# A change to a kernel

A Trainium2 kernel in raw Bass. Each change is traced through the code before it is run; then its result is given, and at the end why.

## The inputs

From the reference program:

~~~python
kernel_name = 'mk_seq_preln_d1_jaxref_r8_60f580'
_drawn_inputs = setup_inputs
def setup_inputs(seed: int=0):
    np.random.seed(seed)
    _w = jnp.asarray
    def _L0_attn_setup():
        import jax, jax.numpy as jnp
        import numpy as np
        DIM = 128
        H = 16
        HD = DIM // H
        BS = 64
        SPARSITY = 0.95
        SCALE = HD ** (-0.5)
        key = jax.random.key(seed)
        k1, k2, k3 = jax.random.split(key, 3)
        B, N = (2, 256)
        x = jax.random.normal(k1, (B, N, DIM), jnp.float32)
        qkv_w = jax.random.normal(k2, (3 * DIM, DIM), jnp.float32) * DIM ** (-0.5)
        proj_w = jax.random.normal(k3, (DIM, DIM), jnp.float32) * DIM ** (-0.5)
        proj_b = jnp.zeros((DIM,), jnp.float32)
        return {'x': x, 'qkv_w': qkv_w, 'proj_w': proj_w, 'proj_b': proj_b}
    _L0_attn_in = _L0_attn_setup()
    def _L0_ffn_setup():
        import jax, jax.numpy as jnp
        import numpy as np
        B, S, D, H, E, K = (4, 256, 128, 512, 4, 2)
        key = jax.random.key(seed)
        ks = jax.random.split(key, 7)
        s1 = 1.0 / np.sqrt(D)
        s2 = 1.0 / np.sqrt(H)
        return {'x': jax.random.normal(ks[0], (B, S, D), jnp.float32), 'w1': jax.random.uniform(ks[1], (E, D, H), jnp.float32, -s1, s1), 'b1': jax.random.uniform(ks[2], (E, H), jnp.float32, -s1, s1), 'w2': jax.random.uniform(ks[3], (E, H, D), jnp.float32, -s2, s2), 'b2': jax.random.uniform(ks[4], (E, D), jnp.float32, -s2, s2), 'wr': jax.random.uniform(ks[5], (D, E), jnp.float32, -s1, s1), 'br': jax.random.uniform(ks[6], (E,), jnp.float32, -s1, s1)}
    _L0_ffn_in = _L0_ffn_setup()
    _d = {'L0_attn_x': _L0_attn_in['x'], 'L0_attn_qkv_w': _L0_attn_in['qkv_w'], 'L0_attn_proj_w': _L0_attn_in['proj_w'], 'L0_attn_proj_b': _L0_attn_in['proj_b'], 'L0_ffn_w1': _L0_ffn_in['w1'], 'L0_ffn_b1': _L0_ffn_in['b1'], 'L0_ffn_w2': _L0_ffn_in['w2'], 'L0_ffn_b2': _L0_ffn_in['b2'], 'L0_ffn_wr': _L0_ffn_in['wr'], 'L0_ffn_br': _L0_ffn_in['br']}
    _x0 = _d['L0_attn_x']
    _d['L0_attn_x'] = jax.random.normal(jax.random.fold_in(jax.random.key(seed), 1), (16, 512, 128), dtype=_x0.dtype)
    del _x0
    return _d
def setup_inputs(seed=0):
    import zlib
    import numpy as np
    out = dict(_drawn_inputs(seed))
    spreads = {'L0_attn_proj_b': (0.0, 0.1)}
    factors = {}
    for name, (base, spread) in spreads.items():
        noise = np.random.default_rng([zlib.crc32(name.encode()), seed]).standard_normal(out[name].shape)
        drawn = base * np.exp(spread * noise) if base else spread * noise
        out[name] = jnp.asarray(drawn.astype(out[name].dtype))
    for name, factor in factors.items():
        out[name] = (out[name] * factor).astype(out[name].dtype)
    return out
~~~

## The kernel

This version passes the check below. Parts that the changes do not touch are left out, as marked.

~~~python
from contextlib import ExitStack
import numpy as np
import concourse.bass as bass
from concourse import mybir
F32 = mybir.dt.float32
F32R = mybir.dt.float32r
BF16 = mybir.dt.bfloat16
U32 = mybir.dt.uint32
U16 = mybir.dt.uint16
ALU = mybir.AluOpType
ACT = mybir.ActivationFunctionType
AXX = mybir.AxisListType.X
P = 128
B, N, D = 16, 512, 128
H = 16
HD = D // H
BS = 64
M = N // BS
T = N // P
SCALE = HD ** -0.5
EPS = 1e-5
E, HID = 4, 512
C = HID // P
QUADS = 4
HQ = H // QUADS
HH = H // 2
HALF = M // 2
KEYS = 2 * BS
# ... lines 29 to 32 left out
ROW = 3 * BS
# ... lines 34 to 39 stand in the diff
    def next(self, *use):
        self.at[use] = len(self.at) + 1
        return self.at[use] - 1
# ... lines 43 to 48 left out
def layer(nc, x, wqkv_t, wproj_t, proj_b, w1, b1_t, w2, b2, wr, br, ident, head_sum,
          head_one, block_rank, row_mine, row_base, expert_before, expert_rows, own_block, head_mask,
          query_rows, key_rows, out):
    with ExitStack() as ctx:
        def sb(name, shape, dt=F32):
            return ctx.enter_context(nc.sbuf_tensor(name, shape, dt))
# ... lines 55 to 60 left out
        wproj = sb("wproj", [P, D])
# ... lines 62 to 67 left out
        idn = sb("idn", [P, P])
# ... lines 69 to 74 left out
        neg_half = sb("neg_half", [P, T])
# ... lines 76 to 78 left out
        mT = sb("mT", [P, E])
        NX, N2, NG = 3, 3, E
        xs = [sb(f"xs{i}", [P, T, D]) for i in range(NX)]
        x2 = [sb(f"x2{i}", [P, T, D]) for i in range(N2)]
        stats = sb("stats", [P, T, 6])
        mv = sb("mv", [P, T, 2])
        veps = sb("veps", [P, T])
        rstd = sb("rstd", [P, T])
# ... lines 87 to 93 left out
        vals = [sb(f"vals{i}", [P, M, KEYS]) for i in range(2)]
# ... lines 95 to 102 left out
        crank = sb("crank", [P, M])
# ... lines 104 to 116 stand in the diff
        mv2 = sb("mv2", [P, T, 2])
        veps2 = sb("veps2", [P, T])
        rstd2 = sb("rstd2", [P, T])
# ... lines 120 to 124 left out
        level, before = sb("level", [P, T, E, E]), sb("before", [P, T, E, E])
# ... lines 126 to 135 left out
        own = sb("own", [P, M, M])
# ... lines 137 to 143 stand in the diff
        gbh = gbh[0:M * M, :]
        qrows, krows, gbias = hid[0:M * M, 8, :], hid[0:M * M, 9, :], hid[0:M * M, 11, 0:P]
# ... lines 146 to 152 left out
        o_ps = ps("o_ps", [P, HQ, P])
        v_ps = ps("v_ps", [P, N])
        a_ps = ps("a_ps", [P, N])
        y_ps = ps("y_ps", [P, N])
# ... lines 157 to 164 left out
        bank_a, bank_v, bank_y = (Bank(sem(f"{n}_full"), sem(f"{n}_free")) for n in "avy")
        banks = {"a": (bank_a, a_ps), "v": (bank_v, v_ps), "y": (bank_y, y_ps)}
        dve_set, bias_hidden, bias_mask, experts_added, w1_copied, w1_split = (
            sem(n) for n in ("dve_set", "bias_hidden", "bias_mask", "experts_added", "w1_copied", "w1_split"))
        constant_out = sem("constant_out")
        mean_done, rstd_done, xpb_done, xn_done, xnhi_done = (
            sem(n) for n in ("mean_done", "rstd_done", "xpb_done", "xn_done", "xnhi_done"))
# ... lines 172 to 174 left out
        scored, blockmaxed, shifted, exped, weighted_done = (
            sem(n) for n in ("scored", "blockmaxed", "shifted", "exped", "weighted_done"))
        o_copied, o_turned, att_done, k_high = sem("o_copied"), sem("o_turned"), sem("att_done"), sem("k_high")
        mean2_done, rstd2_done, xn2_done, split_hi, split_lo = (
            sem(n) for n in ("mean2_done", "rstd2_done", "xn2_done", "split_hi", "split_lo"))
        logits_less, gexp_done, up_full, gelued = (
            sem(n) for n in ("logits_less", "gexp_done", "up_full", "gelued"))
# ... lines 182 to 188 stand in the diff
            return k % C if k < UP_SPREAD else 2 + k % 2
# ... lines 190 to 204 left out
        stages = (2, 3, 4, 5)
# ... lines 206 to 211 left out
        def heads_of(ap):
            return ap.rearrange("p (h o) -> p h o", o=1)
        def block_ap(ap):
# ... lines 215 to 220 stand in the diff
                pe.matmul(dst, left_hi, right_lo, start=False, stop=False)
                return pe.matmul(dst, left_lo, right_hi, start=False, stop=True)
            def columns(b, use, src):
                was = bank_a.next(use, b)
                if was:
                    pe.wait_ge(bank_a.free, was)
# ... lines 227 to 229 left out
            def a_columns(b):
                pe.wait_ge(xn_done, b + 1)
                columns(b, "xnT", xn)
# ... lines 233 to 240 left out
            def a_products(b):
                was = bank_a.next("products", b)
                pe.wait_ge(bank_a.free, was)
                pe.wait_ge(qk_done, b + 1)
                pe.matmul(a_ps[:, 0:M * M], hsum[:], qk[:].rearrange("p m n -> p (m n)"),
                          start=True, stop=True).then_inc(bank_a.full, 1)
            def scores(b, m):
# ... lines 248 to 254 left out
                if m < 2 and b >= 2:
                    pe.wait_ge(gelued, UPS * (b - 2) + (UP_SPREAD if m == 0 else UPS))
                elif u >= 2:
                    pe.wait_ge(exped, u - 1)
                for g in range(QUADS):
                    queries = qdiag[m // HALF][:, g, :, m % HALF * BS:(m % HALF + 1) * BS]
                    ins = pe.matmul(s_ps[i][:, g * HQ * BS:(g + 1) * HQ * BS].rearrange("p (h s) -> p h s", s=BS), keys[j][:, m, g, :],
                                    queries, start=g % 2 == 0, stop=False, skip_group_check=True)
# ... lines 263 to 275 stand in the diff
                pe.wait_ge(bank_v.free, was)
                for k in range(2):
                    ins = pe.transpose(v_ps[:, k * P // 2:(k + 1) * P // 2].bitcast(BF16), rmax[m % 2][:, k, :], idn16[:])
                ins.then_inc(bank_v.full, 1)
            def shift(b, m):
                i = m % 2
                pe.wait_ge(bank_v.free, bank_v.at["max", b, m])
# ... lines 283 to 287 left out
                ins.then_inc(shifted, 1)
# ... lines 289 to 315 stand in the diff
            def c_route(b, tiles):
                if tiles[0] == 0:
                    was = bank_a.next("route", b)
                    pe.wait_ge(bank_a.free, was)
# ... lines 320 to 323 left out
            def c_up(b, k):
                e, c, i = k // C, k % C, up_bank(k)
# ... lines 326 to 333 stand in the diff
                    pe.wait_ge(gelued, UPS * b)
# ... lines 335 to 338 left out
            def c_down(b, n, bank="y"):
                (of, dst), e, c = banks[bank], n // C, n % C
                if c == 0:
                    was = of.next("down", b, e)
# ... lines 343 to 348 left out
            def c_gates(b):
                was = bank_a.next("gate", b)
                pe.wait_ge(gate_done, b + 1)
                pe.wait_ge(bank_a.free, was)
                pe.transpose(a_ps[0:E * T, 0:P], gate[:].rearrange("p e t -> p (e t)"), idn[:]).then_inc(bank_a.full, 1)
# ... lines 354 to 361 left out
            def bias_out():
                was = bank_y.next("bias_out", 0)
# ... lines 364 to 368 left out
                ins.then_inc(bank_y.full, 1)
            def bias_sum():
                was = bank_y.next("bias_sum", 0)
                pe.wait_ge(bank_y.free, was)
# ... lines 373 to 379 stand in the diff
                pe.wait_ge(sel_out[0], 16)
                pe.wait_ge(bank_y.free, len(bank_y.at))
                for _ in range(times):
                    pe.matmul(y_ps[:, 0:3 * D], wqkvhi[:, 0:D], wqkvhi[:], start=True, stop=True)
            def begin(b):
# ... lines 385 to 390 stand in the diff
            project(0, "k", "y")
            project(0, "v", "v")
# ... lines 393 to 398 left out
            project(1, "q")
            a_products(1)
# ... lines 401 to 423 stand in the diff
                    if m in (3, 5, 7):
                        o_columns(b, (m - 3) // 2)
                    if m in (4, 6):
                        o_project(b, (m - 4) // 2)
                    if ahead and m in stages[:3]:
# ... lines 429 to 464 stand in the diff
                for n in range(C * e, C * (e + 1)):
                    c_down(b, n, bank)
# ... lines 467 to 490 left out
        def vector(v):
# ... lines 492 to 504 left out
            def rows(src, m_v, rs, dst, done):
# ... lines 506 to 508 left out
            def a_stats(b):
                v.wait_ge(x_in[b % NX], 16 * times(b, NX))
# ... lines 511 to 517 stand in the diff
                v.wait_ge(xnhi_done, b + 1)
                v.tensor_tensor(xnlo[:], a_ps[:], xnhi[:].bitcast(F32), ALU.subtract).then_inc(bank_a.free, 1)
            def a_q_sum(b):
                v.wait_ge(bank_a.full, bank_a.at["q", b])
                return step(v.tensor_reduce(qsum[:], block_ap(a_ps[:]), AXX, ALU.add))
            def a_q_parts(b):
                if b >= 1:
                    v.wait_ge(q_out, 2 * 16 * b)
                v.wait_ge(dve_step, step(v.tensor_copy(qhi, a_ps[:])))
                v.tensor_tensor(qlo, a_ps[:], qhi.bitcast(F32), ALU.subtract).then_inc(bank_a.free, 1)
            def a_k_low(b):
                kview = block_ap(a_ps[:])
                v.wait_ge(k_high, b + 1)
                total = step(v.tensor_reduce(ksum[:], kview, AXX, ALU.add))
                v.tensor_tensor(stage[:, :, 0, :], kview, stage[:, :, 1, :].bitcast(F32), ALU.subtract).then_inc(bank_a.free, 1)
                return total
# ... lines 534 to 544 left out
            def a_qk(total):
                v.wait_ge(dve_step, total)
                v.tensor_tensor(qk[:], heads_of(qsum[:]).broadcast_to([P, M, M]),
                                ksum[:].rearrange("p (o n) -> p o n", o=1).broadcast_to([P, M, M]),
                                ALU.mult).then_inc(qk_done, 1)
# ... lines 550 to 574 left out
            def row_max(b, m):
                u = b * M + m
                v.wait_ge(bank_v.full, bank_v.at["max", b, m])
                if u >= 2:
                    v.wait_ge(shifted, u - 1)
                v.tensor_reduce(nmax[m % 2][:].rearrange("h (b c) -> h b c", b=2),
# ... lines 581 to 607 stand in the diff
                v.wait_ge(bank_a.full, bank_a.at["v", min(b + 2, B - 1)])
                if b == B - 1:
                    v.wait_ge(up_full, UPS * b)
                v.tensor_copy(xn2hi[:], xn2T[:]).then_inc(split_hi, 1)
            def c_route(b):
                v.wait_ge(bank_a.full, bank_a.at["route", b])
                v.tensor_tensor(logit[:], a_ps[:, 0:T * E].rearrange("p (t e) -> p t e", e=E),
                                brs[:].rearrange("p (o e) -> p o e", o=1).broadcast_to([P, T, E]), ALU.add).then_inc(bank_a.free, 1)
            def c_logits(b):
# ... lines 617 to 640 left out
            def c_gates_turned(b):
                v.wait_ge(bank_a.full, bank_a.at["gate", b])
                if b >= 1:
                    v.wait_ge(gates_out, 16 * b)
                v.tensor_copy(gateT[:], a_ps[0:E * T, 0:P]).then_inc(bank_a.free, 1)
# ... lines 646 to 668 left out
            def bias_out():
                v.wait_ge(bank_y.full, bank_y.at["bias_out", 0])
                v.tensor_tensor(cexp, y_ps[0:E, 0:D], b2s, ALU.add).then_inc(bank_y.free, 1)
            def bias_sum():
                v.wait_ge(bank_y.full, bank_y.at["bias_sum", 0])
                v.tensor_tensor(mexp, y_ps[0:E, 0:D], cexp, ALU.subtract).then_inc(bank_y.free, 1)
                v.wait_ge(bank_y.free, bank_y.at["bias_sum", 0])
                v.tensor_tensor(mexp, mexp, b2s, ALU.add).then_inc(experts_added, 1)
            v.memset(hone[:], 0.0).then_inc(dve_set, 1)
# ... lines 678 to 687 stand in the diff
            v.tensor_copy(wqkvhi[:], wqkv[:]).then_inc(dve_set, 1)
            v.wait_ge(dve_set, WQKV_HI)
            v.tensor_tensor(wqkvlo[:], wqkv[:], wqkvhi[:].bitcast(F32), ALU.subtract).then_inc(dve_set, 1)
# ... lines 691 to 698 left out
            tied = a_select(0)
            v.tensor_copy(idn16[:], idn[:]).then_inc(dve_set, 1)
# ... lines 701 to 704 left out
            a_qk(total)
            a_q_parts(1)
# ... lines 707 to 721 stand in the diff
                    if m in (4, 6):
                        o_project(b, (m - 4) // 2)
# ... lines 724 to 729 left out
                    if ahead and m == 2:
                        q_total = a_q_sum(b + 1)
                        a_q_parts(b + 1)
                    if ahead and m == 3:
                        k_total = a_k_low(b + 1)
# ... lines 735 to 763 stand in the diff
            c_gated(b - 1, 0)
            c_route(b)
            ranked = c_logits(b)
# ... lines 767 to 781 left out
        def scalar(act):
            def a_columns(b):
                act.wait_ge(bank_a.full, bank_a.at["xnT", b])
                if b >= 3:
                    act.wait_ge(up_full, UPS * (b - 2))
                act.copy(xnhi[:], a_ps[:]).then_inc(xnhi_done, 1)
            def a_v(b, bank="a"):
                of, src = banks[bank]
# ... lines 790 to 793 left out
                act.copy(stage[:, :, 2, :].bitcast(F32), block_ap(src[:])).then_inc(of.free, 1)
            def a_k_high(b):
                act.wait_ge(bank_a.full, bank_a.at["k", b])
                act.wait_ge(table_out, 16 * b)
# ... lines 798 to 807 stand in the diff
                if u >= 2:
                    act.wait_ge(weighted_done, u - 1)
                act.activation(prob[m % 2][:].rearrange("p h s -> p (h s)"), s_ps[m % 2][:], ACT.Exp,
                               scale=SCALE).then_inc(exped, 1)
# ... lines 812 to 826 stand in the diff
                    act.wait_ge(split_hi, b)
                    act.wait_ge(split_lo, b)
                    act.wait_ge(bank_a.full, bank_a.at["route", b - 1])
                act.copy(xn2T[:], a_ps[:]).then_inc(bank_a.free, 1)
            def c_logits(b):
                act.wait_ge(logits_less, b + 1)
# ... lines 833 to 838 stand in the diff
                    of = bank_of("down", b - 1, k // C)
                    act.wait_ge(of.full, of.at["down", b - 1, k // C])
                act.activation(hid[:, k, :], up_ps[up_bank(k)], ACT.Gelu, bias=b1s[:, k:k + 1]).then_inc(gelued, 1)
            a_columns(0)
            a_v(0, "v")
            a_columns(1)
            a_v(1, "v")
# ... lines 846 to 882 stand in the diff
            for k in range(UPS):
                c_up(B - 1, k)
        def pool(g):
            inverses = 0
            def inverse(b, m_v, ve, rs, mean_of, done):
# ... lines 888 to 893 left out
            def a_rows(b):
                i = b % NX
                g.wait_ge(xn_done, b + 1)
                g.tensor_tensor(xs[i][:], xs[i][:], projb[:].rearrange("p (o d) -> p o d", o=1).broadcast_to([P, T, D]),
                                ALU.add).then_inc(xpb_done, 1)
# ... lines 899 to 908 left out
            def c_split(b):
                g.wait_ge(split_hi, b + 1)
                g.tensor_tensor(xn2lo[:], xn2T[:], xn2hi[:].bitcast(F32), ALU.subtract).then_inc(split_lo, 1)
# ... lines 912 to 927 left out
            g.wait_ge(dve_set, NEG_HALF)
# ... lines 929 to 932 left out
            a_rows(0)
# ... lines 934 to 959 stand in the diff
                c_sum(b - 1, e)
            for e in range(1, E):
                c_sum(b, e)
        def sync(s):
# ... lines 964 to 970 stand in the diff
                    s.dma_start(dst if isinstance(dst, bass.AP) else dst[:], src).then_inc(arrived, 16)
            def put_table(b, of_k, of_v):
                s.wait_ge(of_k.free, of_k.at["k", b])
# ... lines 974 to 980 stand in the diff
                if b >= 2:
# ... lines 982 to 1016 left out
            def take_values(b):
# ... lines 1018 to 1024 stand in the diff
                take_values(b)
                take_keys(b, 1)
            def store(b):
                of = bank_of("turned", b)
                s.wait_ge(of.free, of.at["turned", b])
                s.dma_start(out[b].rearrange("(t p) d -> p t d", p=P), x2[b % N2][:]).then_inc(out_done[b % N2], 16)
# ... lines 1031 to 1066 left out
            place_q(1, 0)
# ... lines 1068 to 1074 stand in the diff
                if b >= 1 and b + 1 < B:
                    put_q(b + 1)
# ... lines 1077 to 1088 stand in the diff
                        take_gate(b - 1, e)
# ... lines 1090 to 1322 left out
            def inverse(names, m_v, ve, rs):
                g.wait_ge(turn, begins[names[0],])
                g.tensor_scalar(ve[:], m_v[:, :, 1], EPS, None, ALU.add).then_inc(turn, 1)
                g.wait_ge(turn, begins[names[1],])
                g.tensor_tensor(rs[:], ve[:], neg_half[:], ALU.pow).then_inc(turn, 1)
# ... lines 1328 to 1334 left out
        tied = nc.values_load(tieflag[0:1, 0:1], min_val=0, max_val=1)
# ... lines 1336 to 1397 left out
~~~

## The check

Each version is built for the chip and then run in the instruction-level simulator with its race detector on. The run must end, and the outputs must be finite and agree with the reference within bounds. A version can fail by a data race, a semaphore race, a deadlock, NaN or inf, wrong values, a read of memory that it has not written, or a refusal by the build. The simulator fills memory that was never written with NaN and refuses most reads of bytes that still belong to an earlier tile.

## Change 1, to the kernel above

~~~diff
--- before.py
+++ after.py
@@ -34,6 +34,7 @@
 FAR = 1e30
 VW = 32
 UP_SPREAD = 3 * C + 1
+EARLY = 2 * T - 1
 class Bank:
     def __init__(self, full, free):
         self.full, self.free, self.at = full, free, {}
@@ -104,13 +105,14 @@
         selected = sb("selected", [P, HD * ROW])
         index = [sb(f"index{i}", [P, 1], U32) for i in range(2)]
         ties = sb("ties", [P, B])
-        vaug = [sb(f"vaug{i}", [P, H, VW]) for i in range(2)]
+        vaug = [sb(f"vaug{i}", [P, H, VW]) for i in range(3)]
         rmax = [sb(f"rmax{i}", [P, 2, P], BF16) for i in range(2)]
         idn16 = sb("idn16", [P, P], BF16)
         nmax = [sb(f"nmax{i}", [P, BS], BF16) for i in range(2)]
         prob = [sb(f"prob{i}", [P, H, BS]) for i in range(2)]
         oT = sb("oT", [P, HQ, P])
         rden = sb("rden", [P, H])
+        exp_loaded = sb("exp_loaded", [P, T])
         att = sb("att", [P, H, HD])
         attT = sb("attT", [P, P])
         stats2 = sb("stats2", [P, T, 6])
@@ -137,7 +139,7 @@
         hmask = sb("hmask", [P, H])
         gmax, gsumr = sb("gmax", [P, 1]), sb("gsumr", [P, 1])
         hid = sb("hid", [P, E * C, N])
-        w1_landing = hid[:, 0:E, :]
+        w1_landing = hid[:, 2 * E:3 * E, :]
         b2s, cexp, mexp = (hid[0:E, 3 * E, n * D:(n + 1) * D] for n in range(3))
         gq, gk, gqh, gbh, gp, gpT, gv, gatt = (hid[:, n, :] for n in range(8))
         gv, gatt = (r.rearrange("p (t d) -> p t d", d=D) for r in (gv, gatt))
@@ -182,7 +184,7 @@
         gate_done, gates_out, summed = sem("gate_done"), sem("gates_out"), sem("summed")
         gate_in = [sem(f"gate_in{i}") for i in range(NG)]
         dve_step, tie_most, tie_turned = sem("dve_step"), sem("tie_most"), sem("tie_turned")
-        HONE_ZERO, NEG_HALF, ONES4, VAUG_ZERO, VAUG_ONE, WQKV_HI, WQKV_LO, IDN16 = 1, 2, 3, 7, 9, 10, 11, 12
+        HONE_ZERO, NEG_HALF, ONES4, VAUG_ZERO, VAUG_ONE, WQKV_HI, WQKV_LO, IDN16 = 1, 2, 3, 8, 11, 12, 13, 14
         up_ps = [s_ps[0][:, 0:N], s_ps[0][:, N:], s_ps[1][:, 0:N], s_ps[1][:, N:]]
         UPS = E * C
         def up_bank(k):
@@ -215,6 +217,10 @@
             return ap.rearrange("p (m s) -> p m s", s=BS)
         def bank_of(*use):
             return next(of for of, _ in banks.values() if use in of.at)
+        def home_of(*use):
+            return next(place for place in banks.values() if use in place[0].at)
+        def pair_at(u):
+            return divmod(u // 2, T)
         def tensor(pe):
             def exact(dst, left_hi, left_lo, right_hi, right_lo):
                 pe.matmul(dst, left_hi, right_hi, start=True, stop=False)
@@ -263,13 +269,14 @@
                     if g % 2:
                         ins.then_inc(scored, 1)
             def values(b, m):
-                was = bank_v.next("values", b, m)
+                of, dst = banks["y" if b < 2 else "v"]
+                was = of.next("values", b, m)
                 if was:
-                    pe.wait_ge(bank_v.free, was)
+                    pe.wait_ge(of.free, was)
                 if m == 0:
                     pe.wait_ge(own_v_in[b % 2], 16 * times(b, 2))
                     pe.wait_ge(sel_v_in[b % 2], 16 * times(b, 2))
-                pe.transpose(v_ps[:, 0:P], vals[b % 2][:, m, :], idn[:]).then_inc(bank_v.full, 1)
+                pe.transpose(dst[:, 0:P], vals[b % 2][:, m, :], idn[:]).then_inc(of.full, 1)
             def row_max(b, m):
                 was = bank_v.next("max", b, m)
                 pe.wait_ge(blockmaxed, 2 * (b * M + m) + 2)
@@ -289,27 +296,44 @@
             def weighted(b, m):
                 i, u = m % 2, b * M + m
                 pe.wait_ge(exped, u + 1)
-                pe.wait_ge(bank_v.free, bank_v.at["values", b, m])
+                of = bank_of("values", b, m)
+                pe.wait_ge(of.free, of.at["values", b, m])
                 if i == 0 and u >= 2:
-                    pe.wait_ge(att_done, u // 2)
+                    if u // 2 <= EARLY:
+                        pe.wait_ge(o_copied, u // 2)
+                    else:
+                        pe.wait_ge(att_done, u // 2 - EARLY)
                 for h in range(H):
                     ins = pe.matmul(o_ps[32 * (h % HQ):32 * (h % HQ) + VW, h // HQ, i * BS:(i + 1) * BS],
-                                    vaug[i][:, h, :], prob[i][:, h, :], start=True, stop=True)
+                                    vaug[u % 3][:, h, :], prob[i][:, h, :], start=True, stop=True)
                 ins.then_inc(weighted_done, 1)
-            def o_rows(b, pair):
+            def o_rows(b, pair, bank=None):
+                dst = o_ps
+                if bank:
+                    of, dst = banks[bank]
+                    dst = dst[:].rearrange("p (a c) -> p a c", c=P)
+                    pe.wait_ge(of.free, of.next("rows", b, pair))
                 pe.wait_ge(o_copied, b * T + pair + 1)
                 for a in range(HQ):
-                    ins = pe.transpose(o_ps[:, a, :], oT[:, a, :], idn[:])
-                ins.then_inc(o_turned, 1)
-            def o_columns(b, pair):
-                was = bank_v.next("att", b, pair)
-                pe.wait_ge(att_done, b * T + pair + 1)
-                pe.wait_ge(bank_v.free, was)
-                pe.transpose(v_ps[:, 0:P], att[:].rearrange("p h d -> p (h d)"), idn[:]).then_inc(bank_v.full, 1)
-            def o_project(b, pair):
-                was = bank_v.next("proj", b, pair)
-                pe.wait_ge(bank_v.free, was)
-                pe.matmul(v_ps[:, 0:P], attT[:], wproj[:], start=True, stop=True).then_inc(bank_v.full, 1)
+                    ins = pe.transpose(dst[:, a, :], oT[:, a, :], idn[:])
+                ins.then_inc(of.full if bank else o_turned, 1)
+            def o_columns(b, pair, bank="v"):
+                of, dst = banks[bank]
+                was, n = of.next("att", b, pair), b * T + pair
+                if n < EARLY:
+                    rows_of = bank_of("rows", b, pair)
+                    pe.wait_ge(rows_of.free, rows_of.at["rows", b, pair])
+                else:
+                    pe.wait_ge(att_done, n - EARLY + 1)
+                pe.wait_ge(of.free, was)
+                pe.transpose(dst[:, 0:P], att[:].rearrange("p h d -> p (h d)"), idn[:]).then_inc(of.full, 1)
+            def o_project(b, pair, bank="v"):
+                of, dst = banks[bank]
+                was = of.next("proj", b, pair)
+                att_of = bank_of("att", b, pair)
+                pe.wait_ge(att_of.free, att_of.at["att", b, pair])
+                pe.wait_ge(of.free, was)
+                pe.matmul(dst[:, 0:P], attT[:], wproj[:], start=True, stop=True).then_inc(of.full, 1)
             def c_columns(b):
                 pe.wait_ge(xn2_done, b + 1)
                 columns(b, "xn2T", xn2)
@@ -326,8 +350,8 @@
                 if k == 0:
                     pe.wait_ge(split_hi, b + 1)
                     pe.wait_ge(split_lo, b + 1)
-                    if b == 0:
-                        pe.wait_ge(w1_split, E)
+                if b == 0 and c == 0:
+                    pe.wait_ge(w1_split, e + 1)
                 if up_before(k) is not None:
                     pe.wait_ge(gelued, UPS * b + up_before(k) + 1)
                 elif b == B - 1:
@@ -373,7 +397,7 @@
                 pe.wait_ge(dve_set, ONES4)
                 pe.matmul(y_ps[0:E, 0:D], ones4[:], cexp, start=True, stop=True).then_inc(bank_y.full, 1)
             def bias_columns():
-                bank_y.next("bias_columns", 0)
+                pe.wait_ge(bank_y.free, bank_y.next("bias_columns", 0))
                 pe.wait_ge(experts_added, 1)
                 pe.transpose(y_ps[:, 0:E], mexp, idn[0:E, 0:E]).then_inc(bank_y.full, 1)
             def keep_busy(times):
@@ -385,6 +409,37 @@
                 scores(b, 0)
                 if b >= 1:
                     values(b, 0)
+            def early(b):
+                for m in range(M):
+                    u, (att_to, rows_to) = b * M + m, (("a", "y"), ("y", "v"))[b]
+                    row_max(b, m)
+                    if m + 1 < M:
+                        scores(b, m + 1)
+                    if m + 1 < M and u >= 1:
+                        values(b, m + 1)
+                    shift(b, m)
+                    if u == 0:
+                        values(b, m)
+                        values(b, m + 1)
+                    if u >= 4 and u % 2 == 0:
+                        o_columns(*pair_at(u - 4), att_to)
+                    if u >= 5 and u % 2:
+                        o_project(*pair_at(u - 5), att_to)
+                    if u >= 3 and u % 2:
+                        o_rows(*pair_at(u - 3), rows_to)
+                    if m >= 1:
+                        weighted(b, m - 1)
+                    if b == 1 and m == 1:
+                        a_columns(b + 1)
+                    if b == 1 and m in stages[:3]:
+                        project(b + 1, "qkv"[stages.index(m)])
+                    if b == 1 and m == stages[3]:
+                        a_products(b + 1)
+                    if b == 1 and m == 6:
+                        c_columns(b - 1)
+                    if b == 1 and m == 7:
+                        c_route(b - 1, range(T))
+                weighted(b, M - 1)
             pe.wait_ge(weights_in, FIRST)
             a_columns(0)
             pe.wait_ge(dve_set, WQKV_LO)
@@ -401,23 +456,45 @@
             keep_busy(10)
             begin(0)
             pe.wait_ge(dve_set, IDN16)
-            for b in range(B):
-                ahead = b >= 1 and b + 1 < B
+            early(0)
+            begin(1)
+            early(1)
+            for k in range(UPS):
+                c_up(0, k)
+                if k == 0:
+                    o_columns(1, T - 2)
+                if k == 1:
+                    o_rows(1, T - 1)
+                    bias_out()
+                if k == 2:
+                    o_project(1, T - 2)
+                if k == 3:
+                    o_columns(1, T - 1)
+                if k == 4:
+                    bias_sum()
+                if k == 5:
+                    o_project(1, T - 1)
+                if k == 6:
+                    c_gates(0)
+                if k == 8:
+                    bias_columns()
+                if k == UP_SPREAD:
+                    begin(2)
+            for b in range(2, B):
+                ahead = b + 1 < B
                 for m in range(M):
-                    if m >= 1 and b >= 2:
+                    if m >= 1:
                         weighted(b, m - 1)
                     row_max(b, m)
-                    if m >= 1 and b < 2:
-                        weighted(b, m - 1)
                     edge = m in (0, M - 1)
-                    if b >= 2 and edge:
+                    if edge:
                         c_down(b - 2, 2 * m)
                     if m + 1 < M:
                         scores(b, m + 1)
                     shift(b, m)
-                    if b >= 1 and m == 0:
+                    if m == 0:
                         c_columns(b - 1)
-                    if b >= 1 and m == 1:
+                    if m == 1:
                         c_route(b - 1, (2, 3))
                     if m in (2, 4, 6):
                         o_rows(b, (m - 2) // 2)
@@ -429,36 +506,30 @@
                         project(b + 1, "qkv"[stages.index(m)])
                     if ahead and m == stages[3]:
                         a_products(b + 1)
-                    if b >= 2 and not edge:
+                    if not edge:
                         c_down(b - 2, 2 * m)
                     if ahead and m == 1:
                         a_columns(b + 1)
-                    if b >= 2:
-                        c_down(b - 2, 2 * m + 1)
-                    if b == 0 and m == 0:
-                        values(b, m)
+                    c_down(b - 2, 2 * m + 1)
                     if m + 1 < M:
                         values(b, m + 1)
-                    if b >= 1 and m == 0:
+                    if m == 0:
                         c_route(b - 1, (0, 1))
-                    if b == 1 and m >= 3 and m < 6:
-                        (bias_out, bias_sum, bias_columns)[m - 3]()
                 weighted(b, M - 1)
                 o_project(b, T - 2)
                 for k in range(UPS):
-                    if b >= 1:
-                        c_up(b - 1, k)
+                    c_up(b - 1, k)
                     if k == 1:
                         o_rows(b, T - 1)
                     if k == 3:
                         o_columns(b, T - 1)
                     if k == 5:
                         o_project(b, T - 1)
-                    if k == 6 and b >= 1:
+                    if k == 6:
                         c_gates(b - 1)
-                    if k == 8 and b >= 2:
+                    if k == 8:
                         c_turn(b - 2)
-                    if k == (UP_SPREAD if b >= 1 else 0) and b + 1 < B:
+                    if k == UP_SPREAD and b + 1 < B:
                         begin(b + 1)
             b = B - 1
             def c_downs(b, e, bank):
@@ -511,7 +582,7 @@
                 mean(xs[b % NX], stats, mv, mean_done)
             def a_rows(b):
                 v.wait_ge(rstd_done, b + 1)
-                if b >= 2:
+                if b >= 3:
                     v.wait_ge(bank_a.full, bank_a.at["xn2T", b - 2])
                 rows(xs[b % NX], mv, rstd, xn, xn_done)
             def a_columns(b):
@@ -581,27 +652,35 @@
                                 v_ps[:, 0:P].bitcast(BF16).rearrange("h (b g c) -> h b c g", b=2, g=4), AXX, ALU.max,
                                 negate=True).then_inc(bank_v.free, 1)
             def o_rows(b, pair):
-                n, heads = b * T + pair, o_ps[:].rearrange("p a (h r) -> p (a h) r", r=VW)
-                v.wait_ge(o_turned, n + 1)
+                n, src = b * T + pair, o_ps[:].rearrange("p a c -> p (a c)")
+                if n < EARLY:
+                    of, src = home_of("rows", b, pair)
+                    v.wait_ge(of.full, of.at["rows", b, pair])
+                else:
+                    v.wait_ge(o_turned, n - EARLY + 1)
+                heads = src[:, :].rearrange("p (a r) -> p a r", r=VW)
                 v.wait_ge(dve_step, step(v.reciprocal(heads_of(rden[:]), heads[:, :, HD:HD + 1])))
                 if n >= 1:
-                    v.wait_ge(bank_v.full, bank_v.at["att", (n - 1) // T, (n - 1) % T])
+                    was = ("att", (n - 1) // T, (n - 1) % T)
+                    v.wait_ge(bank_of(*was).full, bank_of(*was).at[was])
                 v.tensor_tensor(att[:], heads[:, :, 0:HD], heads_of(rden[:]).broadcast_to([P, H, HD]),
-                                ALU.mult).then_inc(att_done, 1)
+                                ALU.mult).then_inc(of.free if n < EARLY else att_done, 1)
             def o_project(b, pair):
-                v.wait_ge(bank_v.full, bank_v.at["proj", b, pair])
+                of, src = home_of("proj", b, pair)
+                v.wait_ge(of.full, of.at["proj", b, pair])
                 if pair == 0:
                     v.wait_ge(xpb_done, b + 1)
                     if b >= N2:
                         v.wait_ge(out_done[b % N2], 16 * times(b - N2, N2))
-                v.tensor_tensor(x2[b % N2][:, pair, :], v_ps[:, 0:P], xs[b % NX][:, pair, :],
-                                ALU.add).then_inc(bank_v.free, 1)
+                v.tensor_tensor(x2[b % N2][:, pair, :], src[:, 0:P], xs[b % NX][:, pair, :],
+                                ALU.add).then_inc(of.free, 1)
             def c_stats(b):
-                v.wait_ge(bank_v.free, bank_v.at["proj", b, T - 1])
+                of = bank_of("proj", b, T - 1)
+                v.wait_ge(of.free, of.at["proj", b, T - 1])
                 mean(x2[b % N2], stats2, mv2, mean2_done)
             def c_rows(b):
                 v.wait_ge(rstd2_done, b + 1)
-                v.wait_ge(bank_a.full, bank_a.at["xnT", min(b + 1, B - 1)])
+                v.wait_ge(bank_a.full, bank_a.at["xnT", 2 if b == 0 else min(b + 1, B - 1)])
                 rows(x2[b % N2], mv2, rstd2, xn2, xn2_done)
             def c_split(b):
                 v.wait_ge(bank_a.free, bank_a.at["xn2T", b])
@@ -678,10 +757,11 @@
             v.memset(neg_half[:], -0.5).then_inc(dve_set, 1)
             v.memset(ones4[:], 1.0).then_inc(dve_set, 1)
             for i in range(2):
+                v.memset(rmax[i][:], 0.0).then_inc(dve_set, 1)
+            for i in range(3):
                 v.memset(vaug[i][:], 0.0).then_inc(dve_set, 1)
-                v.memset(rmax[i][:], 0.0).then_inc(dve_set, 1)
             v.wait_ge(dve_set, VAUG_ZERO)
-            for i in range(2):
+            for i in range(3):
                 v.memset(vaug[i][:, :, HD:HD + 1], 1.0).then_inc(dve_set, 1)
             a_stats(0)
             v.wait_ge(weights_in, FIRST)
@@ -707,15 +787,55 @@
             tied = a_select(1)
             bias_masked()
             block_max(0, 0)
-            for b in range(B):
-                ahead = b >= 1 and b + 1 < B
+            for b in range(2):
+                for m in range(M):
+                    u = b * M + m
+                    row_max(b, m)
+                    if b == 1 and m == 7:
+                        c_split(0)
+                    if m + 1 < M:
+                        block_max(b, m + 1)
+                    if u >= 5 and u % 2:
+                        o_project(*pair_at(u - 5))
+                    if u >= 3 and u % 2:
+                        o_rows(*pair_at(u - 3))
+                    if b == 0 and m == 4:
+                        a_stats(2)
+                    if b == 1 and m == 0:
+                        a_rows(2)
+                    if b == 1 and m == 1:
+                        a_columns(2)
+                    if b == 1 and m == 2:
+                        q_total = a_q_sum(2)
+                        a_q_parts(2)
+                    if b == 1 and m == 3:
+                        k_total = a_k_low(2)
+                        a_qk(max(q_total, k_total))
+                        c_stats(0)
+                    if b == 1 and m == 4:
+                        c_rows(0)
+                    if b == 1 and m == 5:
+                        tied = a_select(2)
+                if b == 0:
+                    block_max(1, 0)
+            c_route(0)
+            ranked = c_logits(0)
+            o_rows(1, T - 1)
+            bias_out()
+            o_project(1, T - 2)
+            c_gates(0, ranked)
+            bias_sum()
+            a_stats(3)
+            o_project(1, T - 1)
+            c_stats(1)
+            c_rows(1)
+            c_gates_turned(0)
+            block_max(2, 0)
+            for b in range(2, B):
+                ahead = b + 1 < B
                 for m in range(M):
                     row_max(b, m)
-                    if b == 1 and m == 4:
-                        bias_out()
-                    if b == 1 and m == 5:
-                        bias_sum()
-                    if b >= 1 and m == 1:
+                    if m == 1:
                         c_route(b - 1)
                     if m + 1 < M:
                         block_max(b, m + 1)
@@ -735,29 +855,23 @@
                         a_qk(max(q_total, k_total))
                     if ahead and m == 5:
                         tied = a_select(b + 1)
-                    if b >= 1 and m == 6:
+                    if m == 6:
                         ranked = c_logits(b - 1)
                         c_split(b - 1)
-                    if b >= 1 and m == 7:
+                    if m == 7:
                         c_gates(b - 1, ranked)
-                    if b >= 2 and m % 2:
+                    if m % 2:
                         c_gated(b - 2, m // 2)
                 o_project(b, T - 2)
-                if b == 0:
-                    block_max(b + 1, 0)
-                if b >= 1 and b + 2 < B:
+                if b + 2 < B:
                     a_stats(b + 2)
                 o_rows(b, T - 1)
                 o_project(b, T - 1)
                 c_stats(b)
-                if b == 0:
-                    a_stats(b + 2)
                 c_rows(b)
-                if b >= 1:
-                    c_gates_turned(b - 1)
-                if b >= 2:
-                    c_add(b - 2)
-                if b >= 1 and b + 1 < B:
+                c_gates_turned(b - 1)
+                c_add(b - 2)
+                if b + 1 < B:
                     block_max(b + 1, 0)
             b = B - 1
             c_split(b)
@@ -798,10 +912,11 @@
                 act.copy(stage[:, :, 1, :], block_ap(a_ps[:])).then_inc(k_high, 1)
             def values(b, m):
                 u = b * M + m
-                act.wait_ge(bank_v.full, bank_v.at["values", b, m])
-                if u >= 2:
-                    act.wait_ge(weighted_done, u - 1)
-                act.copy(vaug[m % 2][:, :, 0:HD], v_ps[:, 0:P].rearrange("p (h d) -> p h d", d=HD)).then_inc(bank_v.free, 1)
+                of, src = home_of("values", b, m)
+                act.wait_ge(of.full, of.at["values", b, m])
+                if u >= 3:
+                    act.wait_ge(weighted_done, u - 2)
+                act.copy(vaug[u % 3][:, :, 0:HD], src[:, 0:P].rearrange("p (h d) -> p h d", d=HD)).then_inc(of.free, 1)
             def shift_exp(b, m):
                 u = b * M + m
                 act.wait_ge(shifted, u + 1)
@@ -812,15 +927,20 @@
             def o_copy(b, pair):
                 n = b * T + pair
                 act.wait_ge(weighted_done, 2 * n + 2)
-                if n >= 1:
-                    act.wait_ge(o_turned, n)
+                if 1 <= n <= EARLY:
+                    was = ("rows", (n - 1) // T, (n - 1) % T)
+                    act.wait_ge(bank_of(*was).full, bank_of(*was).at[was])
+                elif n >= 1:
+                    act.wait_ge(o_turned, n - EARLY)
                 act.copy(oT[:].rearrange("p a c -> p (a c)"), o_ps[:].rearrange("p a c -> p (a c)")).then_inc(o_copied, 1)
             def o_columns(b, pair):
                 n = b * T + pair
-                act.wait_ge(bank_v.full, bank_v.at["att", b, pair])
+                of, src = home_of("att", b, pair)
+                act.wait_ge(of.full, of.at["att", b, pair])
                 if n >= 1:
-                    act.wait_ge(bank_v.full, bank_v.at["proj", (n - 1) // T, (n - 1) % T])
-                act.copy(attT[:], v_ps[:, 0:P]).then_inc(bank_v.free, 1)
+                    was = ("proj", (n - 1) // T, (n - 1) % T)
+                    act.wait_ge(bank_of(*was).full, bank_of(*was).at[was])
+                act.copy(attT[:], src[:, 0:P]).then_inc(of.free, 1)
             def c_columns(b):
                 act.wait_ge(bank_a.full, bank_a.at["xn2T", b])
                 if b >= 1:
@@ -833,6 +953,8 @@
                 act.activation(gexp[:], gexp[:], ACT.Exp).then_inc(gexp_done, 1)
             def c_up(b, k):
                 act.wait_ge(up_full, UPS * b + k + 1)
+                if k == 2 * E and b == 0:
+                    act.wait_ge(w1_split, E)
                 if k == 3 * E and b == 0:
                     act.wait_ge(constant_out, 16)
                 if k % C == 0 and b >= 1:
@@ -846,37 +968,67 @@
             act.wait_ge(experts_in, THIRD)
             act.activation(g1[:], b1s[:].rearrange("p (e c) -> p e c", e=E), ACT.Gelu).then_inc(bias_hidden, 1)
             act.wait_ge(dve_set, VAUG_ONE)
-            for b in range(B):
+            act.activation(exp_loaded[:], neg_half[:], ACT.Exp)
+            for b in range(2):
+                for m in range(M):
+                    u = b * M + m
+                    if m + 1 < M and u >= 1:
+                        values(b, m + 1)
+                    shift_exp(b, m)
+                    if u == 0:
+                        values(b, m)
+                        values(b, m + 1)
+                    if m in (2, 4, 6):
+                        o_copy(b, (m - 2) // 2)
+                    if u >= 4 and u % 2 == 0:
+                        o_columns(*pair_at(u - 4))
+                    if b == 1 and m == 1:
+                        a_columns(2)
+                    if b == 1 and m == stages[1]:
+                        a_k_high(2)
+                    if b == 1 and m == stages[2]:
+                        a_v(2)
+                    if b == 1 and m == 6:
+                        c_columns(0)
+                o_copy(b, T - 1)
+                if b == 0:
+                    values(1, 0)
+            o_columns(1, T - 2)
+            c_logits(0)
+            for k in range(UPS):
+                c_up(0, k)
+                if k == 3:
+                    o_columns(1, T - 1)
+                if k == 8:
+                    act.wait_ge(bank_y.full, bank_y.at["bias_columns", 0])
+                    act.copy(mT[:], y_ps[:, 0:E]).then_inc(bank_y.free, 1)
+                if k == UP_SPREAD:
+                    values(2, 0)
+            for b in range(2, B):
                 for m in range(M):
                     if m in (2, 4, 6):
                         o_copy(b, (m - 2) // 2)
                     shift_exp(b, m)
-                    if b >= 1 and m == 0:
+                    if m == 0:
                         c_columns(b - 1)
-                    if b >= 1 and b + 1 < B and m == 1:
+                    if b + 1 < B and m == 1:
                         a_columns(b + 1)
-                    if b >= 1 and b + 1 < B and m == stages[1]:
+                    if b + 1 < B and m == stages[1]:
                         a_k_high(b + 1)
-                    if b >= 1 and b + 1 < B and m == stages[2]:
+                    if b + 1 < B and m == stages[2]:
                         a_v(b + 1)
                     if m in (3, 5, 7):
                         o_columns(b, (m - 3) // 2)
-                    if b == 0 and m == 0:
-                        values(b, m)
                     if m + 1 < M:
                         values(b, m + 1)
-                    if b >= 1 and m == 7:
+                    if m == 7:
                         c_logits(b - 1)
-                if b == 1:
-                    act.wait_ge(bank_y.full, bank_y.at["bias_columns", 0])
-                    act.copy(mT[:], y_ps[:, 0:E]).then_inc(bank_y.free, 1)
                 o_copy(b, T - 1)
                 for k in range(UPS):
-                    if b >= 1:
-                        c_up(b - 1, k)
+                    c_up(b - 1, k)
                     if k == 3:
                         o_columns(b, T - 1)
-                    if k == (UP_SPREAD if b >= 1 else 0) and b + 1 < B:
+                    if k == UP_SPREAD and b + 1 < B:
                         values(b + 1, 0)
             c_columns(B - 1)
             c_logits(B - 1)
@@ -934,26 +1086,32 @@
             a_select(0)
             a_rows(1)
             a_select(1)
-            for b in range(B):
+            inverse(2, mv, veps, rstd, mean_done, rstd_done)
+            a_rows(2)
+            inverse(0, mv2, veps2, rstd2, mean2_done, rstd2_done)
+            split_w1(0)
+            a_select(2)
+            split_w1(1)
+            split_w1(2)
+            c_split(0)
+            split_w1(3)
+            inverse(3, mv, veps, rstd, mean_done, rstd_done)
+            inverse(1, mv2, veps2, rstd2, mean2_done, rstd2_done)
+            for b in range(2, B):
                 for m in range(M):
-                    if b >= 1 and b + 1 < B:
+                    if b + 1 < B:
                         if m == 1:
                             a_rows(b + 1)
                         if m == stages[3] + 1:
                             a_select(b + 1)
-                    if b == 1 and m >= 2 and m < 2 + E:
-                        split_w1(m - 2)
-                    if b >= 2 and m in (4, 6):
+                    if m in (4, 6):
                         c_sum(b - 2, m // 2 - 1)
-                    if b >= 1 and m == 6:
+                    if m == 6:
                         c_split(b - 1)
-                if b >= 2:
-                    c_sum(b - 2, E - 1)
-                if b >= 1 and b + 2 < B:
+                c_sum(b - 2, E - 1)
+                if b + 2 < B:
                     inverse(b + 2, mv, veps, rstd, mean_done, rstd_done)
                 inverse(b, mv2, veps2, rstd2, mean2_done, rstd2_done)
-                if b == 0:
-                    inverse(b + 2, mv, veps, rstd, mean_done, rstd_done)
             b = B - 1
             c_split(b)
             for e in range(1, E):
@@ -964,7 +1122,8 @@
             def load_x(b):
                 i = b % NX
                 if b >= NX:
-                    s.wait_ge(bank_v.free, bank_v.at["proj", b - NX, T - 1])
+                    of = bank_of("proj", b - NX, T - 1)
+                    s.wait_ge(of.free, of.at["proj", b - NX, T - 1])
                 s.dma_start(xs[i][:], x[b].rearrange("(t p) d -> p t d", p=P)).then_inc(x_in[i], 16)
             def load(arrays, arrived):
                 for dst, src in arrays:
@@ -974,7 +1133,8 @@
                 s.wait_ge(of_v.free, of_v.at["v", b])
                 s.dma_start(channels_of(table[b]), stage[:].bitcast(F32).rearrange("p n t s -> p n (t s)")).then_inc(table_out, 16)
                 if b >= 2:
-                    s.wait_ge(bank_v.full, bank_v.at["values", b - 2, M - 1])
+                    of = bank_of("values", b - 2, M - 1)
+                    s.wait_ge(of.full, of.at["values", b - 2, M - 1])
                 s.dma_start(vals[b % 2][:, :, 0:BS], stage[:, :, VALUE, :].bitcast(F32)).then_inc(own_v_in[b % 2], 16)
             def take_own(b):
                 s.wait_ge(table_out, 16 * (b + 1))
@@ -1018,7 +1178,8 @@
                 for half in range(2):
                     s.wait_ge(sel_out[half], 16 * (b + 1))
                 if b >= 2:
-                    s.wait_ge(bank_v.full, bank_v.at["values", b - 2, M - 1])
+                    of = bank_of("values", b - 2, M - 1)
+                    s.wait_ge(of.full, of.at["values", b - 2, M - 1])
                 s.dma_start(vals[b % 2][:, :, BS:], values_of(chosen[b])).then_inc(sel_v_in[b % 2], 16)
             def take_selected(b):
                 take_keys(b, 0)
@@ -1068,7 +1229,7 @@
             load(heavy, heavy_in)
             place_q(1, 1)
             for b in range(B):
-                if b >= 1 and b + 2 < B:
+                if b >= 2 and b + 2 < B:
                     load_x(b + 2)
                 if b >= 3:
                     store(b - 3)
@@ -1077,12 +1238,14 @@
                     place_q(b + 1, 0)
                     put_table(b + 1, bank_a, bank_a)
                     take_own(b + 1)
+                    if b == 1:
+                        load_x(b + 2)
                     put_selected(b + 1)
                     take_selected(b + 1)
+                    place_q(b + 1, 1)
                     if b == 1:
                         s.wait_ge(experts_added, 1)
                         s.dma_start(constant, mexp).then_inc(constant_out, 16)
-                    place_q(b + 1, 1)
                 if b >= 1:
                     put_gates(b - 1)
                     for e in range(E):
~~~

### Trace

1. Hunks in order.
- `EARLY = 2*T-1 = 7`.
- `vaug` gets 3 slots (+2048 B per partition); `exp_loaded` [P,T] is new (16 B).
- `w1_landing` moves from hid rows 0..3 to 8..11.
- `dve_set` constants are renumbered; helpers `home_of`, `pair_at` are added.
- PE: `values` uses bank y for b<2; `weighted`, `o_rows`, `o_columns`, `o_project` take banks; `c_up` waits `w1_split` per expert; `bias_columns` waits; `early(0)`, `early(1)` and a separate c_up(0) loop replace the first two trips.
- DVE: memsets, `a_rows`, `o_rows`, `o_project`, `c_stats`, `c_rows`, new order.
- ACT: `values`, `o_copy`, `o_columns`, `c_up`, an Exp preload, new order.
- Pool: new order for splits and inverses. Sync: `load_x(3)` and `place_q(b+1,1)` move; bank lookups change.

2. `dve_set` count. hone, neg_half, ones4 give 3; two rmax give 5; three vaug give 8 = VAUG_ZERO; three ones give 11 = VAUG_ONE; then 12, 13, 14. All agree. The Exp preload follows `act.wait_ge(dve_set, VAUG_ONE)`, so `neg_half` (value 2) is written. Nothing reads `exp_loaded`. The total SBUF use cannot be formed; growth is 2064 B.

3. `w1_landing` at rows 8..11. Does a gelu overwrite it before the split has read it? ACT writes `hid[:, k, :]`; rows 0..7 are outside, and at k = 8 it waits `w1_split >= E`. Row 12 holds b2s, cexp, mexp, disjoint, and k = 12 still waits `constant_out`. qrows, krows, gbias share rows 8, 9, 11, which the gelus also overwrite; their loads are in omitted lines, in code that must already come after the gelus. PE at c == 0 waits `w1_split >= e+1`, and pool splits in order 0, 1, 2, 3. Closed.

4. `vaug[u % 3]`. ACT writes slot u after `weighted_done >= u-2`, which means weighted(u-3), the last reader of that slot, is done. `weighted` waits the free count of its own values. Closed.

5. Early trips, b=0. u=0: max in v, scores(0,1), shift, values 0 and 1 in y. ACT does exp 0, then values 0, 1. u=1: scores(0,2) waits exped 1, values(0,2) in y, weighted(0,0). u=2: weighted(0,1) brings weighted_done to 2; ACT `o_copy(0,0)` after exp 2 makes o_copied 1. u=3: values(0,4) in y, then `o_rows(0,0)` in y waits that value's free, which ACT gives before exp 3 (weighted_done >= 2 holds). weighted(0,2) has u//2 = 1 and waits o_copied 1. DVE frees y from `o_rows`. u=4: values(0,5) waits this free; `o_columns(0,0)` goes to a. ACT `o_copy(0,1)` waits weighted_done 4, given by weighted(0,3) later in the same PE trip, and PE needs no ACT attT copy to get there. u=5: proj in a, rows(0,1) in y. No cycle.

6. Turn of the sequence. After u=7, weighted(0,7), then begin(1): values(1,0) waits y free of rows(0,2), which DVE gives in its m=7 before block_max(1,0). ACT copies values(1,0) after o_copy(0,3). Both sides have the same order. u=8: att(0,2) in y. u=9: proj(0,2) in y and rows(0,3) in v, waiting free of max(1,1). u=10: max(1,2) waits rows(0,3) free; DVE did that in m=1. The att and proj of one pair share a bank because u-4 even and u-5 odd fall in the same b.

7. Do several engines incrementing one `free` make a count ambiguous? Each `next` use waits for all earlier uses to be freed (`was` is the number before it); `bias_columns` now does so too. Only one use per bank is outstanding, so each count has one meaning, and no PE write meets a DVE or ACT read of the same bank. The collision of a PE write with a DVE or ACT read in the Trainium skill's page on PSUM is thereby avoided for a, v and y.

8. Buffers behind the banks. oT: `o_copy(n)` waits full of rows(n-1). att: DVE waits att(n-1) full. attT: ACT waits proj(n-1) full. o_ps: an even `weighted` waits o_copied u//2 up to 7, so its reader is done. Pair 7 = (1,3) turns inside o_ps: o_turned becomes 1, DVE waits 7-7+1 = 1, att_done becomes 1, and weighted(2,0) with u//2 = 8 waits att_done 1. Pair 8: ACT waits o_turned 1, DVE o_turned 2, PE att_done 2. Exact. Pair 6 = (1,2) is still early, rows in v at u=15, and its `o_columns` uses its rows' free.

9. Head layout. y_ps or v_ps column a*128 + 32*(h%4) + r, viewed `"p (a r)"` with r=32, gives 16 heads in order h = 4a + h%4. Same for flattened o_ps. The multiply has one PSUM tensor and rden in SBUF. Legal.

10. Work for b=2 inside b=1. `a_rows(2)` lost its xn2T wait. The old xn reader is PE a_columns(1); DVE a_columns(1) waited xnhi_done 2, which ACT gave after that full. Ordered. Bank a: xnT 2, q, k, v, products, xn2T 0, route 0; DVE and ACT serve it at m = 1, 2, 3, 4, 5, 6 in the same order. `c_stats(0)` at m=3 follows proj(0,3) at u=11.

11. Of bank a's counts `c_rows(1)` waits only for xnT(2), which PE issued at m=1, before c_columns(0) at m=6 read xn2. Is xn2 overwritten early? DVE c_split(0) at m=7 waits `bank_a.free` of xn2T(0), after PE has read xn2, and it precedes c_rows(1) on DVE. Closed there. For b>=2, xnT(b+1) follows c_columns(b-1).

12. `c_route(0, range(T))`: tiles[0] == 0 takes the bank; the line that increments full is omitted, so which test triggers it is not visible. The printed call passes all four tiles at once, including the last.

13. The c_up(0) phase. PE: k=0 att(1,2) in v, k=1 rows(1,3) and bias_out, k=2 proj(1,2), k=3 att(1,3), k=4 bias_sum, k=5 proj(1,3), k=6 gates, k=8 bias_columns. DVE: route, logits, rows(1,3), bias_out, proj(1,2), gates, bias_sum, a_stats(3), proj(1,3), stats, rows, turned. Orders match. ACT does o_columns(1,2) and c_logits before gelu 0; c_up(0,0) needs split_lo from pool, which needs a_select(2) and DVE c_split(0), both before. s_ps reuse: weighted(1,7) waited exped 16. begin(2) at k=13 waits gelued 13, which needs constant_out.

14. Sync at b=1: put_q(2), place_q, table, own, load_x(3) (proj(0,3) free), selected, place_q(2,1), then constant after experts_added. Everything before the wait for experts_added needs nothing later than early(1), and experts_added comes from DVE's bias_sum, after PE's bias_sum at k=4 and so without gelu 12; so constant_out arrives and gelu 12 proceeds. Pool inverse(3) needs a_stats(3), which needs load_x(3), independent of pool. inverse(1) then releases c_rows(1).

15. Weighing. No fault was found. The riskiest new access is c_rows(1) overwriting xn2; `v.wait_ge(bank_a.free, bank_a.at["xn2T", b])` in c_split(0) closes it. What remains is omitted text: `c_route`'s increment and unseen users of moved names. The forecast is a pass.

Verdict before the run: it passes the check (chance of passing: 80 in 100).

### Result

The version passed the check. It also gave the right result on a Trainium2 chip.

## Why change 1 passed

A near version failed with a data race:

~~~text
RaceCondition: Single-core race (core 0)
WRITE(hid) without proper synchronization with prior op READ(hid) which is Pool instruction #32, but this WRITE is only synchronized with Pool instructions through #30.
Prior Instruction I-14447 :  PL TensorTensor wait:S[w1_copied]>=4 out=[dt.float32r@w1lo_set+1536:[[2048, 128], [1, 512]]] in=[dt.float32@hid_set+1536:[[8192, 128], [1, 512]], dt.float32@w1hi_set+1536:[[2048, 128], [1, 512]]] op=AluOpType.subtract  update:S[w1_split]++1
[cut]
~~~

From that version to this one (the hunks that bear on the fault; 6 others are left out):

~~~diff
--- before.py
+++ after.py
@@ -139,5 +140,5 @@
         gmax, gsumr = sb("gmax", [P, 1]), sb("gsumr", [P, 1])
         hid = sb("hid", [P, E * C, N])
-        w1_landing = hid[:, 0:E, :]
+        w1_landing = hid[:, 2 * E:3 * E, :]
         b2s, cexp, mexp = (hid[0:E, 3 * E, n * D:(n + 1) * D] for n in range(3))
         gq, gk, gqh, gbh, gp, gpT, gv, gatt = (hid[:, n, :] for n in range(8))
@@ -949,4 +954,6 @@
             def c_up(b, k):
                 act.wait_ge(up_full, UPS * b + k + 1)
+                if k == 2 * E and b == 0:
+                    act.wait_ge(w1_split, E)
                 if k == 3 * E and b == 0:
                     act.wait_ge(constant_out, 16)
~~~

The riskiest place is the landing area that w1 shares with the gelu output. Before the change PE waited `pe.wait_ge(w1_split, E)` ahead of every up product; now it waits only `e + 1` per expert, so a gelu may run while Pool still splits later experts.

Two lines keep it right: `w1_landing = hid[:, 2 * E:3 * E, :]`, so gelus 0 to 7 miss the landing, and on ACT `if k == 2 * E and b == 0: act.wait_ge(w1_split, E)`, before gelu 8 writes row 8. The move alone would not do: at k = 8 PE asks only for a count of 3, while row 11 is read by the fourth split.

The near version landed in rows 0 to 3 without the ACT wait. Its message shows the Pool subtract reading `hid_set+1536`, which is row 3 at 512 per row, in the instruction that increments `w1_split`, unordered with a write of hid. The message cuts off the writer; likely it is gelu 3, allowed by a PE wait for only 1. The gap from #32 to #30 fits if Pool ran in the printed order there and `split_w1(3)` is two instructions, the second being this subtract: `split_lo` from `c_split(0)` orders Pool only up to the instruction before `split_w1(3)`.

The deciding rule, from the message, is that a write must be ordered after every earlier read of its bytes; the lines that meet it are in the code.

The trace in hindsight. The forecast was right. Step 3 decided it, with the moved rows and the ACT wait at k = 8, although step 15 named the overwrite of xn2 as riskiest.

Step 6 is false in "u-4 even and u-5 odd": `o_project` runs at odd u, so u-5 is even, for example 4 at u=9; the shared bank still follows. Step 10 is false in "serve it at m = 1, 2, 3, 4, 5, 6" for all seven uses: PE issues route 0 at m=7 and DVE takes it after the loop. Step 11's last sentence does not hold at b = B - 1: there `c_rows` waits for xnT(B-1), which PE issues before `c_columns(B-2)`, and it is `c_split(B-2)` on DVE that closes it. Step 14 is false in "independent of pool": `load_x(3)` waits for proj(0,3), which follows `xpb_done` from Pool's `a_rows(0)`; that Pool work is earlier in Pool's order, so no cycle arises.

Steps 3 and 12 rested on left-out lines: the loads of `qrows` and `krows`, and the increment in `c_route`. The pass settles the latter for this run; it does not show the tie path.

To carry over. When one wait for all parts of a staged load is split into waits per part, check each later write over the landing rows against the last part's read. Here, with the ACT wait standing only at k = 8, moving the landing and waiting for the full count on the writing engine were both needed.
